# Causal multi-head attention with layer norm, projection and a gated MLP

A Trainium2 kernel in raw Bass, and a series of changes to it. Each change is traced through the code, then its result is given.

The kernel runs a prologue, one body per batch and an epilogue, each written out per engine. A body has 36 slots, nine steps for each of four head groups, and every slot has two halves. The tensor engine writes scores from `k_st` and `q_st` into three `st` banks, the scalar engine exponentiates them into `pexp`, the gpsimd engine masks the diagonals, and value products accumulate in `acc`. Projections, transposes and MLP products share four `ring` banks, handed over by `ring_ready` and `ring_free`. Query and key parts pass through `parts_dram` into the stacks, counted by `parts_out` and `stack_in`, and row maxima go through `mx_p` and `mT` into rows of `q_st`, counted by `mrow_in`.

## The inputs

The reference program's inputs, by name, type and shape:

~~~text
L0_attn_x: float32 [8, 1024, 256]
L0_attn_W_attn: float32 [256, 768]
L0_attn_b_attn: float32 [768]
L0_attn_W_proj: float32 [256, 256]
L0_attn_b_proj: float32 [256]
L0_ffn_w_gate: int32 [768, 256]
L0_ffn_w_up: int32 [768, 256]
L0_ffn_w_down: int32 [256, 768]
~~~

## The kernel

This version passes the check below. Parts that the changes do not touch are left out, as marked.

~~~python
import numpy as np
import concourse.bass as bass
from concourse import mybir
from contextlib import ExitStack
B, T, C, H, D, HID = 8, 1024, 256, 16, 16, 768
P = 128
TT = T // P
GROUPS, GH = 4, 4
STEPS = 9
MIXED = 2
CH = 512
PARTS = 3
MROW = PARTS * D
TROW = MROW
MAXROW = TROW + TT
FAR = 65504.0
SIDE = 64
LEAD = 12
NST, NRING, NSET = 3, 4, 3
STACK_LOADS = 12
QK_BITS = 5
QK_SCALE = 4.0 ** QK_BITS
M_UNIT = 32768.0
QSCALE = 1.0 / 127.0
OUT_BITS = 4
OUT_UNIT = 2.0 ** OUT_BITS
EPS = 1e-5
NEG = -3.0e38
BLOCKS = [[(0, 0)], [(0, 1), (0, 3)], [(0, 2), (1, 6)], [(1, 4)], [(1, 5), (1, 7)], [(1, 0)], [(1, 1)], [(1, 2)], [(1, 3)]]
ITEMS = ('BF', 'EA', 'FF', 'FF', 'AE', 'AF', 'EA', 'EF', 'BF')
def width(qc, kb):
    return (qc + 1) * CH - max(qc * CH, kb * P)
def placed(n):
    found, at = [], 0
    for qc, kb in BLOCKS[n]:
        found.append((qc, kb, at))
        at += width(qc, kb)
    assert at == CH
    return found
def diagonals(n):
    return [at for qc, kb, at in placed(n) if kb >= 4 * qc]
def value_blocks(n):
    return [(n, k) for k in range(len(BLOCKS[n])) if (n, k) != (MIXED, 1)] + [(MIXED, 1)] * (n == MIXED + 1)
# ... lines 44 to 57 left out
SEGMENTS = item_segments()
TASKS = {
# ... lines 60 to 96 left out
SLOTS = GROUPS * STEPS
PRO_LN = [("LNS", p) for p in range(4)] + [("LNR",)] + [("LNA", tt) for tt in range(TT)]
FRONT = sorted([e for e, found in SEGMENTS.items() if all(t < 4 for t, _, _, _ in found)],
               key=lambda e: any(p for _, _, _, p in SEGMENTS[e]))
BACK = [e for e in SEGMENTS if e not in FRONT]
AHEAD = [(s, h) for s in range(STEPS, LEAD) for h in range(2)]
PRO_IN = [("TX", 0, 0), ("TX", 1, 0), ("TX", 0, 1), ("TX", 1, 1)]
PRO_QD = [("QD", 0, 0, 0), ("QD", 1, 0, 0)]
BESIDE = ([("QK", 0, which, c) for which in range(2) for c in range(2)]
# ... lines 106 to 112 left out
def mx(items):
    return [("MX", s, h) for s, h in items]
PRO_MX = ([("QD", 0, 1, 0)] + mx(FRONT[:1]) + [("QD", 1, 1, 0)] + mx(FRONT[1:2])
          + beside(mx(FRONT[2:]), [("QD", which, p, 1) for which in range(2) for p in range(2)], 1)
          + beside(mx(BACK + AHEAD[:1]), BESIDE, 2) + [("MT", 0)] + mx(AHEAD[1:]))
PRO = PRO_LN + PRO_IN + PRO_QD + PRO_MX
SUBS = [t for t in PRO if t[0] in ("QD", "QK")]
def maxima_at(kind, slot, half):
    return [("MX", slot, half)] if has_max(kind, slot) else []
EPI = [("YT", 3, 1), ("FT", 2), ("FT", 3), ("FP", 2), ("FP", 3)]
END_FROM = 16
END_TASKS = {
# ... lines 125 to 141 left out
def of_next(task):
    return task[0] in ("LNS", "LNR", "LNA", "TX", "QK") or task in (("V", 0, 0), ("MT", 0))
# ... lines 144 to 151 left out
LAG = {
# ... lines 153 to 157 left out
PART_OF = {"HI": "UPU", "LO": "UPU", "FP_G": "FP", "FP_X": "FP"}
# ... lines 159 to 180 left out
ORDER = {"pro": PRO, "epi": EPI}
# ... lines 182 to 192 left out
    def at(self, kind, i, event):
        k = self.base[kind] + self.seen[kind].index(event) + 1
        return k + (i - 1) * self.each if kind == "mid" else k
# ... lines 196 to 204 left out
BANK = bank_uses()
HID_SCALE = 0.25 * OUT_UNIT * QSCALE ** 3
NEWTON = 3
SCALE_STEPS = 14
RSTD_STEPS = 2 + 4 * NEWTON
LN_EACH = 2 * TT + RSTD_STEPS
USES = [Tally(lambda k, t, b=b: [(t, name) for name in names_of(k, t) if BANK[k, t, name] == b])
        for b in range(NRING)]
BY = {name: Tally(lambda k, t, name=name: [t] if t[0] in name.split("+") else [])
# ... lines 214 to 217 left out
def last_max(kind, i, t):
    u = 0 if kind == "pro" else t[1] or GROUPS
    return kind, i, [e for e in ORDER[kind] if e[0] == "MX" and max_of(kind, 0, e[1])[0] == u][-1]
# ... lines 221 to 230 left out
def mt_before(kind, i, task):
    g = task[1]
    if g != 1:
        return kind, i, ("MT", (g - 1) % GROUPS)
    return body_before(kind, i) + (("MT", 0),)
# ... lines 236 to 244 left out
def stand(eng, sem):
    eng.sem_inc(sem, 1)
def build_program(nc, x, w_attn, b_attn, w_proj, b_proj, w_gate_t, w_up_t, w_down_t, rope_cos, rope_sin, out):
    fp32, bf16, fp16, i32 = mybir.dt.float32, mybir.dt.bfloat16, mybir.dt.float16, mybir.dt.int32
    ALU, ACT, AX = mybir.AluOpType, mybir.ActivationFunctionType, mybir.AxisListType
    parts_dram = nc.dram_tensor("parts_scratch", (2, 2, 2, P, T), fp16).ap()
    x_tiles = x.rearrange("b (t p) c -> b p t c", p=P)
    out_tiles = out.rearrange("b (t p) c -> b p t c", p=P)
    with ExitStack() as ctx:
        def sb(name, shape, dt):
            return ctx.enter_context(nc.sbuf_tensor(name, shape, dt))
        def sem(name):
            return ctx.enter_context(nc.semaphore(name))
# ... lines 258 to 287 left out
        xl1 = sb("xl1", [P, 2, CH], fp16)
        q_st = sb("q_st", [P, GROUPS, 2, T], fp16)
        k_st = sb("k_st", [P, GROUPS, 2, T], fp16)
        v_pad = sb("v_pad", [P, TT, H, D + 1], fp32)
        pexp = sb("pexp", [P, NSET * GH, CH], fp32)
        yT = sb("yT", [P, 2, CH], fp32)
        yn = sb("yn", [P, TT, C], fp32)
        ynT = sb("ynT", [P, 2, 2, 2, 2 * P], fp16)
        w_pr16 = sb("w_pr16", [P, 2, 2, C], fp16)
        yrec = sb("yrec", [P, 4, 4 * GH], fp32)
        mx_a = sb("mx_a", [P, 2, 2, 2, TT], fp32)
        mx_b = sb("mx_b", [P, 2, 2, 2, TT // 2], fp32)
        mx_p = sb("mx_p", [P, TT, GH, 2], fp16)
        mT = sb("mT", [2 * GH, T], fp16)
        hT = sb("hT", [P, 2, HID // P, CH], fp16)
        th = sb("th", [P, 2, CH], fp32)
        ga = sb("ga", [P, 2, CH], fp32)
        ups = sb("ups", [P, 2, CH], fp32)
        hf = sb("hf", [P, 2, CH], fp32)
        g2 = sb("g2", [P, TT, C], fp32)
        cosb = g2[:, 0, :].rearrange("p (a n) -> p a n", a=2)
        sinb = g2[:, 1, :].rearrange("p (a n) -> p a n", a=2)
        xo = sb("xo", [P, 2, 2, C], fp32)
        so = sb("so", [P, 2, 2 * C], fp32)
        q_rows, k_rows = (hf[:, u, :].bitcast(fp16) for u in range(2))
        w_top = sb("w_top", [P, 4], fp32)
# ... lines 314 to 329 left out
        st = ctx.enter_context(nc.psum_tensor("st", [P, NST, CH], fp32))
        ring = ctx.enter_context(nc.psum_tensor("ring", [P, NRING, CH], fp32))
        acc = ctx.enter_context(nc.psum_tensor("acc", [P, CH], fp32))
# ... lines 333 to 395 left out
        block = ctx.enter_context(nc.Block())
        def turn(eng, we, wo, cos, sin, tmp, chain, base=0, scale=None):
            for dst, a, b in ((tmp[0], we, cos), (tmp[1], wo, sin), (tmp[2], wo, cos), (tmp[3], we, sin)):
                if scale is None:
# ... lines 400 to 405 left out
            return eng.tensor_tensor(wo, tmp[2], tmp[3], ALU.add)
        def wide(part, which, kt, cols):
            return (w_wide[:, part, which, kt, :, :].rearrange("p q (a r d) -> p (q a) r d", a=2, d=D),
                    cols.rearrange("p (q o d) -> p q o d", o=1, d=D).broadcast_to([P, 4, 4, D]))
        def normalise(eng, tt):
            eng.tensor_scalar(xn[:, tt, :], xn[:, tt, :], lnv[:, tt, 0:1], rstd[:, tt:tt + 1],
                              ALU.subtract, ALU.mult).then_inc(xn_ready, 1)
# ... lines 413 to 436 left out
        def wait_ready(eng, kind, i, task, name=""):
            eng.wait_ge(ring_ready[bank(kind, task, name)], use(kind, i, task, name))
        def wait_done(eng, kind, i, task, name=""):
            eng.wait_ge(ring_free[bank(kind, task, name)], use(kind, i, task, name))
        def load_stack(eng, pause, i, g, which, stores):
            stack = (q_st, k_st)[which]
            eng.wait_ge(parts_out[which], 16 * stores)
            stand(eng, pause)
            wait(eng, st_ready, STEPS * GH * (4 * i + g - GROUPS + 1))
            rows = parts_dram[g // 2, which, :, 64 * (g % 2):64 * (g % 2) + 64, :]
            parted = rows.rearrange("s (p a d) n -> a s d p n", a=2, d=D)
            for a in range(2):
                for r, part in enumerate((0, 0, 1) if which == 0 else (0, 1, 0)):
                    eng.dma_start(stack[SIDE * a + D * r:SIDE * a + D * r + D, g, :, :], parted[a, part])\
                        .then_inc(stack_in[g], 16)
        def rows_of_maxima(eng, g, heads):
            for jj in heads:
                row = SIDE * (jj // 2) + MAXROW
                eng.dma_start(q_st[row:row + 2, g, jj % 2, :], mT[2 * jj:2 * jj + 2, :]).then_inc(mrow_in[g], 16)
        def run(engine, body, prologue, epilogue):
            prologue()
            body("first", 0)
            for i in range(1, B - 1):
                body("mid", i)
            body("last", B - 1)
            epilogue()
        w_raw = {
            "gate": hT[:, 0, :, :].rearrange("p m n -> p (m n)").bitcast(i32).rearrange("p (k n) -> p k n", k=2),
            "up": hT[:, 1, :, :].rearrange("p m n -> p (m n)").bitcast(i32).rearrange("p (k n) -> p k n", k=2),
            "down": yn[:, :, :].rearrange("p t c -> p (t c)")[:, 0:6 * C].bitcast(i32)
                .rearrange("p (k n) -> p k n", k=6),
        }
        @block.sync
        def _(sp):
            def store_parts(kind, i, hf_, which):
                for c in range(2):
                    if kind == "pro":
                        sp.wait_ge(sub_done, SUBS.index(("QK", hf_, which, c)) + 1)
                    else:
                        wait_done(sp, kind, i, ("QK", hf_, which, c))
                    stand(sp, sp_stand)
                sp.dma_start(parts_dram[hf_, which].rearrange("a p n -> p a n"),
                             parts[:, which, :, :]).then_inc(parts_out[which], 16)
            def load_stacks(i, g, stores):
                for which in range(2):
# ... lines 482 to 513 left out
            def task(kind, i, t):
                if t[0] == "QK":
                    _, hf_, which, c = t
                    if t == [u for u in BY["QK"].seen[kind] if u[1:3] == (hf_, which)][-1]:
                        store_parts(kind, i, hf_, which)
                        if hf_ == 0 and t == [u for u in BY["QK"].seen[kind] if u[1] == 0][-1]:
                            for g in range(2):
                                load_stacks(i + 1, g, 2 * i + 3)
                if t[0] == "MT":
                    store_maxima(kind, i, t[1])
                if t[0] == "FP":
                    store_out(kind, i, t)
                    if kind == "last" and t == ("FP", 3):
                        load_xo(i, 0)
                        load_xo(i, 1)
                    if t[1] < 2:
                        load_xo(own_batch(i, t), t[1] + 2)
            def prologue():
                sp.dma_start(w_qkv, w_attn.rearrange("(k p) n -> p k n", p=P)).then_inc(w_in["attn"], 16)
                for h in range(2):
                    sp.dma_start(xn[:, 4 * h:4 * h + 4, :], x_tiles[0][:, 4 * h:4 * h + 4, :]).then_inc(x_first[h], 16)
                sp.dma_start(b_four[:, :], b_attn[:, 0:2 * C].rearrange("o (t p) -> (o t) p", p=P)).then_inc(w_in["bias"], 16)
                sp.dma_start(cos_four[:, :], rope_cos[0:1, :].rearrange("o (t n) -> (o t) n", n=SIDE))\
                    .then_inc(w_in["rope_four"], 16)
                sp.dma_start(sin_four[:, :], rope_sin[0:1, :].rearrange("o (t n) -> (o t) n", n=SIDE))\
                    .then_inc(w_in["rope_four"], 16)
                sp.dma_start(cosb, rope_cos.rearrange("p (a n) -> p a n", a=2)).then_inc(w_in["rope"], 16)
                sp.dma_start(sinb, rope_sin.rearrange("p (a n) -> p a n", a=2)).then_inc(w_in["rope"], 16)
                sp.dma_start(w_pr[:, :, :], w_proj.rearrange("(k p) n -> p k n", p=P)).then_inc(w_in["proj"], 16)
                sp.dma_start(b_pr[:, :], b_proj.broadcast_to([P, C])).then_inc(w_in["rest"], 16)
                sp.dma_start(b_vc[:, :], b_attn[:, 2 * C:3 * C].rearrange("o (k p) -> p (o k)", p=P),
                             allow_slow_non_contiguous=True).then_inc(w_in["bias_v"], 16)
                sp.wait_ge(k_const, 5)
                lasting_rows(1, GROUPS, kr_in)
                sp.wait_ge(const_ready, 7)
                sp.dma_start(tri[64:P, :, :], tri[0:64, :, :]).then_inc(tri_in, 16)
                sp.dma_start(w_raw["gate"], w_gate_t.rearrange("(k p) n -> p k n", p=P)).then_inc(w_in["gate"], 16)
                sp.dma_start(w_raw["up"], w_up_t.rearrange("(k p) n -> p k n", p=P)).then_inc(w_in["up"], 16)
                sp.dma_start(w_raw["down"], w_down_t.rearrange("(k p) n -> p k n", p=P)).then_inc(w_in["down"], 16)
                sp.wait_ge(sub_done, SUBS.index(("QD", 1, 1, 1)) + 1)
                stand(sp, sp_stand)
                lasting_rows(0, 1, kc_in)
                store_parts("pro", 0, 0, 0)
                store_parts("pro", 0, 0, 1)
                load_stacks(0, 1, 1)
                store_parts("pro", 0, 1, 0)
                store_parts("pro", 0, 1, 1)
                wait_done(sp, "pro", 0, ("MT", 0))
                stand(sp, sp_stand)
                rows_of_maxima(sp, 0, (0, 1))
                for buf in range(2):
                    sp.sem_inc(o_out[buf], 16)
            def body(kind, i):
                for slot in range(SLOTS):
                    for half in range(2):
                        if half == 0 and slot == 0:
                            load_stacks(i, 2, 2 * i + 2)
                            if kind != "last":
                                wait_ready(sp, *body_before(kind, i), ("TX", 1, 0))
                                stand(sp, sp_stand)
                                load_x(i + 1)
                            if kind != "first":
                                load_xo(i - 1, 0)
                                load_xo(i - 1, 1)
                        if half == 0 and slot == 2:
                            load_stacks(i, 3, 2 * i + 2)
                        for t in parts_at("sync", kind, slot, half):
                            task(kind, i, t)
            def epilogue():
                for t in parts_of("sync", EPI):
                    task("epi", B, t)
                for buf in range(2):
                    sp.wait_ge(o_out[buf], 16 * (2 * B + 1))
            run(sp, body, prologue, epilogue)
        @block.tensor
        def _(pe):
            def take(kind, i, task, name=""):
                b = bank(kind, task, name)
                wait(pe, ring_free[b], use(kind, i, task, name) - 1)
                return ring[:, b, :], ring_ready[b]
            def scores(i, g, n, p):
                if n == 0 and p == 0:
                    pe.wait_ge(mrow_in[g], 16 * GH * (i + 1))
                    if (g, i) == (0, 0):
                        pe.wait_ge(kc_in, 64)
                for qc, kb, at in placed(n):
                    w = width(qc, kb)
                    q0 = (qc + 1) * CH - w
                    for a in range(2):
                        index = GH * (STEPS * (4 * i + g) + n) + 2 * p + a
                        if at == 0:
                            wait(pe, exp_done, index - NST + 1)
                        rows = slice(SIDE * a, SIDE * a + MAXROW + 2)
                        mm = nc.tensor.matmul(st[:, (GH * n + 2 * p + a) % NST, at:at + w],
                                              k_st[rows, g, p, kb * P:(kb + 1) * P],
                                              q_st[rows, g, p, q0:q0 + w], start=True, stop=True)
                        if at + w == CH:
                            mm.then_inc(st_ready, 1)
            def maxima(kind, i, slot, half):
                _, g, s = max_of(kind, i, slot)
# ... lines 614 to 616 left out
                if (s, half) == (0, 0) and (kind, g) != ("pro", 0):
                    batch_of = 0 if kind == "pro" else i + (slot + LEAD) // SLOTS
                    pe.wait_ge(stack_in[g], 16 * STACK_LOADS * (batch_of + (g > 0)))
                whole = (kind, g) == ("pro", 0)
                if (kind, s, half) == ("pro", 0, 0) and g == 1:
                    pe.wait_ge(kr_in, 64)
                at = 0
                for k, (t, k0, w, p) in enumerate(found):
                    for a in range(2):
# ... lines 626 to 633 left out
                        if not diag[0]:
                            mm.then_inc(ready, 1)
                    at += w
                if diag[0]:
                    n = len(found)
                    pitch = found[-1][2]
                    for h in range(2):
                        keys = P if whole and h == 0 else 64
                        first = pitch - P + 64 * h
                        for a in range(2):
# ... lines 644 to 647 left out
                            if h == 1:
                                mm.then_inc(ring_ready[b], 1)
            def values(i, g, n):
                unit = 4 * i + g
                if diagonals(n):
                    pe.wait_ge(tri_done, diag_count(unit, n))
                else:
                    pe.wait_ge(exp_done, GH * (STEPS * unit + n + 1))
                if n in (0, MIXED + 1):
                    wait(pe, acc_out, 2 * unit + (n > 0))
                found = value_blocks(n)
                for k, (m, block_) in enumerate(found):
                    qc, kb, at = placed(m)[block_]
                    w = width(qc, kb)
                    for j in range(GH):
                        mm = nc.tensor.matmul(acc[32 * j:32 * j + D + 1, CH - w:CH], v_pad[:, kb, GH * g + j, :],
                                              pexp[:, GH * (m % NSET) + j, at:at + w],
                                              start=k == 0 and n in (0, MIXED + 1),
                                              stop=k == len(found) - 1 and n in (MIXED, STEPS - 1))
                mm.then_inc(pv_done, 1)
            def products(dst, pairs):
                for k, (left, right) in enumerate(pairs):
                    mm = nc.tensor.matmul(dst, left, right, start=k == 0, stop=k == len(pairs) - 1)
                return mm
            def task(kind, i, t):
                if t[0] == "TX":
                    _, kt, c = t
                    pe.wait_ge(xn_ready, BY["LNA"].at(kind, i, [u for u in BY["LNA"].seen[kind] if u[1] // 4 == c][-1]))
                    dst, ready = take(kind, i, t)
                    for tt in range(4):
                        mm = nc.tensor.transpose(dst[:, tt * P:(tt + 1) * P],
                                                 xn[:, 4 * c + tt, kt * P:(kt + 1) * P], ident[:, :])
                    mm.then_inc(ready, 1)
                if t[0] == "QK":
                    _, hf_, which, c = t
# ... lines 683 to 688 left out
                    products(dst, [pair for kt in range(2)
                                   for pair in ((w16[:, 0, kt, cols], xh[:, kt, toks]), (w16[:, 0, kt, cols], xl[:, kt, toks]),
                                                (w16[:, 1, kt, cols], xh[:, kt, toks]))]).then_inc(ready, 1)
                if t[0] == "QD":
                    _, which, p, c = t
# ... lines 694 to 698 left out
                    products(dst, [pair for kt in range(2)
                                   for pair in ((high[kt], xh[:, kt, toks]), (high[kt], xl[:, kt, toks]),
                                                (low_[kt], xh[:, kt, toks]))]).then_inc(ready, 1)
                if t[0] == "V":
                    _, hf_, tq = t
                    dst, ready = take(kind, i, t)
                    cols = slice(2 * C + hf_ * P, 2 * C + hf_ * P + P)
                    for tt in range(4):
                        toks = slice((4 * tq + tt) * P, (4 * tq + tt + 1) * P)
                        mm = products(dst[:, tt * P:(tt + 1) * P],
                                      [pair for kt in range(2)
                                       for pair in ((xh[:, kt, toks], w16[:, 0, kt, cols]),
                                                    (xh[:, kt, toks], w16[:, 1, kt, cols]),
                                                    (xl[:, kt, toks], w16[:, 0, kt, cols]))])
                    mm.then_inc(ready, 1)
                if t[0] in ("UPG", "UPU"):
                    _, c, m = t
# ... lines 716 to 720 left out
                    products(dst, [(w[:, kt, m * P:(m + 1) * P], xpart[:, kt, 0:CH])
                                   for kt in range(2) for xpart in (high, low)]).then_inc(ready, 1)
                if t[0] == "DN":
                    c, tt = t[1:3]
# ... lines 725 to 727 left out
                    products(dst[:, 0:C], [(hT[:, low, m, tt * P:(tt + 1) * P], w_dn[:, m, :])
                                           for m in range(HID // P) for low in range(2)]).then_inc(ready, 1)
                if t[0] == "YT":
                    _, yg, qc = t
# ... lines 732 to 734 left out
                    for tt in range(4):
                        mm = nc.tensor.transpose(dst[:, tt * P:(tt + 1) * P], yT[:, qc, tt * P:(tt + 1) * P],
                                                 ident[:, :])
                    mm.then_inc(ready, 1)
                if t[0] == "FT":
                    tp = t[1]
# ... lines 741 to 747 left out
                    for kt in range(2):
                        for t2 in range(2):
                            mm = nc.tensor.transpose(dst[:, kt * 2 * P + t2 * P:kt * 2 * P + (t2 + 1) * P],
                                                     yn[:, 2 * tp + t2, kt * P:(kt + 1) * P], ident[:, :])
                    mm.then_inc(ready, 1)
                if t[0] == "FP":
                    tp = t[1]
                    wait_done(pe, kind, i, ("FT",) + t[1:])
                    dst, ready = take(kind, i, t)
                    for t2 in range(2):
                        toks = slice(t2 * P, (t2 + 1) * P)
                        mm = products(dst[:, t2 * C:(t2 + 1) * C],
                                      [pair for kt in range(2)
                                       for pair in ((ynT[:, tp % 2, 0, kt, toks], w_pr16[:, 0, kt, :]),
                                                    (ynT[:, tp % 2, 0, kt, toks], w_pr16[:, 1, kt, :]),
                                                    (ynT[:, tp % 2, 1, kt, toks], w_pr16[:, 0, kt, :]))])
                    mm.then_inc(ready, 1)
                if t[0] == "MT":
                    pe.wait_ge(mp_chain, 3 * BY["MT"].at(kind, i, t))
                    dst, ready = take(kind, i, t)
                    for tt in range(TT):
                        mm = nc.tensor.transpose(dst[0:2 * GH, :].bitcast(fp16)[:, tt * P:(tt + 1) * P],
                                                 mx_p[:, tt, :, :].rearrange("p j a -> p (j a)"), ident16[:, :])
                    mm.then_inc(ready, 1)
                if t[0] == "BP":
                    pe.wait_ge(bv_ready, 1)
                    pe.wait_ge(w_in["proj"], 16)
                    dst, ready = take(kind, i, t)
                    for kt in range(2):
                        mm = nc.tensor.matmul(dst[:, 0:C], bv_wide[:, kt, :], w_pr[:, kt, :], start=kt == 0, stop=kt == 1)
                    mm.then_inc(ready, 1)
            def prologue():
                pe.wait_ge(const_ready, 1)
                pe.wait_ge(scale_chain, 3)
                nc.tensor.transpose(st[0:4, 0, 0:P], w_top[:, :], ident[:, :]).then_inc(wmax_turned, 1)
                pe.wait_ge(scale_chain, 6)
                pe.wait_ge(ones_ready, 1)
                nc.tensor.matmul(st[:, 1, 0:4], ones4[:, :], diag4[:, :], start=True, stop=True)\
                    .then_inc(wmax_turned, 1)
                pe.wait_ge(b_turned, 1)
                nc.tensor.transpose(st[:, 2, 0:4], b_four[:, :], ident[0:4, 0:4]).then_inc(b_spread, 1)
                pe.wait_ge(pick_ready, 2)
                pe.wait_ge(b_dir_chain, 1)
                for p in range(2):
                    mm = nc.tensor.matmul(st[:, 1, 8 + 2 * p:10 + 2 * p], pick[:, p, :],
                                          b_qk[:, :].rearrange("p (w h) -> p w h", h=2)[:, :, 0], start=True, stop=True)
                mm.then_inc(b_spread, 1)
                for t in PRO_IN:
                    task("pro", 0, t)
                for t in PRO_QD:
                    pe.wait_ge(wide_high, 2 * t[1] + 2)
                    pe.wait_ge(wide_low, 2 * t[1] + 2)
                    task("pro", 0, t)
                pe.wait_ge(const_ready, 7)
                pe.wait_ge(tri_in, 16)
                for t in PRO_MX:
                    if t == ("MX",) + FRONT[0]:
                        pe.wait_ge(sub_done, SUBS.index(("QD", 1, 0, 0)) + 1)
                    if t == ("MX",) + FRONT[2]:
                        pe.wait_ge(sub_done, SUBS.index(("QD", 1, 1, 0)) + 1)
                    if t == ("MX",) + BACK[0]:
                        pe.wait_ge(sub_done, SUBS.index(("QD", 1, 1, 1)) + 1)
                    if t == ("V", 0, 0):
                        pe.wait_ge(w_high, 3)
                        pe.wait_ge(w_low, 3)
                    if t[0] == "MX":
                        maxima("pro", 0, t[1], t[2])
                    else:
                        task("pro", 0, t)
                pe.wait_ge(w_ready, 3)
                pe.wait_ge(pr_low, 1)
                wait_done(pe, "pro", 0, ("V", 0, 0))
            def body(kind, i):
                for slot in range(SLOTS):
                    g, n = divmod(slot, STEPS)
                    for half in range(2):
                        scores(i, g, n, half)
                        for m in maxima_at(kind, slot, half):
                            maxima(kind, i, m[1], m[2])
                        if half == 0:
                            for t in tasks_at(kind, slot):
                                task(kind, i, t)
                        elif slot > 0:
                            values(i, *divmod(slot - 1, STEPS))
                        elif kind != "first":
                            values(i - 1, GROUPS - 1, STEPS - 1)
# ... lines 834 to 839 left out
        def _(act):
            def exps(i, g, n, p):
                step = STEPS * (4 * i + g) + n
                if p == 0:
                    wait(act, pv_done, step - NSET + 1 + (n == MIXED + NSET))
                for j in (2 * p, 2 * p + 1):
                    act.wait_ge(st_ready, GH * step + j + 1)
                    nc.scalar.activation(pexp[:, GH * (n % NSET) + j, :], st[:, (GH * n + j) % NST, :], ACT.Exp,
                                         scale=1.0 / (QK_SCALE * np.sqrt(D))).then_inc(exp_done, 1)
            def copy_acc(i, g, qc):
                act.wait_ge(pv_done, STEPS * (4 * i + g) + (MIXED + 1 if qc == 0 else STEPS))
                nc.scalar.activation(yT[:, qc, :], acc[:, :], ACT.Copy).then_inc(acc_out, 1)
            def wait_th(kind, i, t):
                before = tanh_before(kind, i, t)
                if before:
                    wait_done(act, *before)
            def task(kind, i, t):
                b = bank(kind, t)
                src = ring[:, b, :]
                wait_ready(act, kind, i, t)
                if t[0] == "TX":
                    _, kt, c = t
                    if kind != "pro" and c == 1:
                        act.wait_ge(xc_done, 2 * (i + 1))
                    nc.scalar.activation(xh[:, kt, c * CH:(c + 1) * CH], src, ACT.Copy).then_inc(xh_ready, 1)
                if t[0] == "QD":
                    _, which, p, c = t
                    k = SUBS.index(t)
                    wait(act, sub_done, k - 1)
                    nc.scalar.activation(high_of[k % 2], src, ACT.Identity, scale=low[:, which:which + 1],
                                         bias=b_low[:, 2 * p + which:2 * p + which + 1]).then_inc(qd_high, 1)
                    nc.scalar.activation(full_of[k % 2], src, ACT.Identity,
                                         bias=b_dir[:, 2 * p + which:2 * p + which + 1]).then_inc(ring_free[b], 1)
                if t[0] == "QK":
                    _, hf_, which, c = t
                    bias = b_qk[:, 2 * which + hf_:2 * which + hf_ + 1]
                    if (kind, hf_) != ("pro", 0):
                        act.wait_ge(parts_out[which], 16 if kind == "pro" else 16 * (2 * i + 2 + hf_))
                    nc.scalar.activation(parts[:, which, 0, c * CH:(c + 1) * CH], src, ACT.Identity, bias=bias)\
                        .then_inc(qk_high, 1)
                    if kind == "pro":
                        k = SUBS.index(t)
                        wait(act, sub_done, k - 1)
                        nc.scalar.activation(full_of[k % 2], src, ACT.Identity, bias=bias).then_inc(ring_free[b], 1)
                if t[0] == "V":
                    _, hf_, tq = t
                    nc.scalar.activation(v_pad[:, 4 * tq:4 * tq + 4, 8 * hf_:8 * hf_ + 8, 0:D],
                                         src.rearrange("p (t h d) -> p t h d", t=4, d=D), ACT.Copy)\
                        .then_inc(ring_free[b], 1)
                if t[0] == "UPG":
                    wait_th(kind, i, t)
                    nc.scalar.activation(th[:, th_buffer(kind, t), :], src, ACT.Tanh, scale=0.5 * QSCALE)\
                        .then_inc(th_ready, 1)
                if t[0] == "UPU":
                    wait(act, h_full, BY["UPU"].at(kind, i, t) - 2)
                    nc.scalar.activation(ups[:, t[2] % 2, :], src, ACT.Copy, scale=HID_SCALE).then_inc(ring_free[b], 1)
                if t[0] == "DN":
                    wait_th(kind, i, t)
                    nc.scalar.activation(th[:, th_buffer(kind, t), 0:C], src[:, 0:C], ACT.Tanh, scale=1.0 / OUT_UNIT)\
                        .then_inc(th_ready, 1)
                if t[0] == "FT":
                    nc.scalar.activation(ynT[:, t[1] % 2, 0, :, :], src.rearrange("p (k n) -> p k n", k=2),
                                         ACT.Copy).then_inc(yt_high, 1)
                if t[0] == "FP":
                    act.wait_ge(o_ready, BY["FP"].at(kind, i, t))
                    nc.scalar.activation(so[:, t[1] % 2, :], src, ACT.Identity, scale=unit[:, 4:5])\
                        .then_inc(ring_free[b], 1)
                if t[0] == "MT":
                    if kind != "pro":
                        act.wait_ge(mrow_in[(t[1] - 1) % GROUPS], 16 * GH * (i + 1))
                    nc.scalar.activation(mT[:, :], src[0:2 * GH, :].bitcast(fp16), ACT.Copy)\
                        .then_inc(ring_free[b], 1)
            def prologue():
                act.dma_start(b_two[:, :], b_attn[:, 0:2 * C].rearrange("o (a n) -> (o a) n", a=2))\
                    .then_inc(w_in["bias_two"], 16)
                act.wait_ge(warm_ready, 1)
                nc.scalar.activation(warm[:, :], warm[:, :], ACT.Exp)
                for h in range(2):
                    act.wait_ge(x_first[h], 16)
                act.wait_ge(nb_ready, 1)
                for tt in range(TT):
                    nc.scalar.activation(xn[:, tt, :], xn[:, tt, :], ACT.Identity, scale=rstd[:, tt:tt + 1],
                                         bias=nb[:, tt:tt + 1]).then_inc(xn_ready, 1)
                for which in range(2):
                    cols = slice(which * C, which * C + C)
                    act.wait_ge(w_chain, 2 * which + 2)
                    nc.scalar.activation(w16[:, 0, :, cols], w_qkv[:, :, cols], ACT.Copy).then_inc(w_high, 1)
                    for kt in range(2):
                        dst, four = wide(0, which, kt, w_qkv[:, kt, which * C:which * C + SIDE])
                        nc.scalar.activation(dst, four, ACT.Copy).then_inc(wide_high, 1)
                    for kt in range(2):
                        task("pro", 0, ("TX", kt, which))
                act.wait_ge(scale_chain, SCALE_STEPS)
                nc.scalar.activation(w16[:, 0, :, 2 * C:3 * C], w_qkv[:, :, 2 * C:3 * C], ACT.Identity,
                                     scale=unit[:, 2:3]).then_inc(w_high, 1)
                for t in parts_of("scalar", PRO_QD + PRO_MX):
                    if t == ("QD",) + PRO_QD[0][1:]:
                        act.wait_ge(b_dir_chain, 3)
                    if t == ("V", 0, 0):
                        act.wait_ge(ones_ready, 3)
                    task("pro", 0, t)
                act.wait_ge(w_in["proj"], 16)
                nc.scalar.activation(w_pr16[:, 0, :, :], w_pr[:, :, :], ACT.Identity, scale=unit[:, 3:4])\
                    .then_inc(pr_high, 1)
                wait_done(act, "pro", 0, ("MT", 0))
                stand(act, act_stand)
                rows_of_maxima(act, 0, (2, 3))
                act.wait_ge(sub_done, len(SUBS))
            def body(kind, i):
                for slot in range(SLOTS):
                    g, n = divmod(slot, STEPS)
                    for half in range(2):
                        exps(i, g, n, half)
                        if half == 0 and n == 1 and (g > 0 or kind != "first"):
                            copy_acc(i if g else i - 1, (g - 1) % GROUPS, 1)
                        if half == 0 and n == MIXED + 2:
                            copy_acc(i, g, 0)
                        for t in parts_at("scalar", kind, slot, half):
                            task(kind, i, t)
# ... lines 959 to 965 left out
        def _(dve):
# ... lines 967 to 979 left out
                    at = 0
                    for t, k0, w, heads in parts_of_bank:
                        hs = slice(heads[0], heads[-1] + 1)
                        dst = mx_b[:, par, a, hs, t - 4:t - 3] if k0 else mx_a[:, par, a, hs, t:t + 1]
                        src = ring[:, b, at:at + len(heads) * w].rearrange("p (s w) -> p s w", w=w)
                        top_ = nc.vector.reduce_max(dst, src, AX.X)
                        at += len(heads) * w
                    top_.then_inc(ring_free[b], 1)
            def split_maxima(kind, i, t):
                par = t[1] % 2
                base = 3 * (BY["MT"].at(kind, i, t) - 1)
                m = mx_a[:, par, :, :, :]
                m_t = m.rearrange("p a j t -> p t (a j)")
                wait_done(dve, *last_max(kind, i, t), 1)
                nc.vector.tensor_tensor(m[:, :, :, 4:8], m[:, :, :, 4:8], mx_b[:, par, :, :, :], ALU.max)\
                    .then_inc(mp_chain, 1)
                dve.wait_ge(mp_chain, base + 1)
                if kind != "pro":
                    wait_ready(dve, *mt_before(kind, i, t))
                nc.vector.tensor_scalar(mx_p[:, :, :, 0], m_t, -1.0 / M_UNIT, None, ALU.mult).then_inc(mp_chain, 1)
                dve.wait_ge(mp_chain, base + 2)
                nc.vector.scalar_tensor_tensor(out=mx_p[:, :, :, 1], in0=m_t, scalar=-1.0 / M_UNIT,
                                               in1=mx_p[:, :, :, 0], op0=ALU.mult,
                                               op1=ALU.subtract).then_inc(mp_chain, 1)
            def stats(kind, i, p):
                if p == 0 and kind != "pro":
                    dve.wait_ge(x_in, 16 * ln_number(kind, i))
                if p % 2 == 0 and kind == "pro":
                    dve.wait_ge(x_first[p // 2], 16)
                for tt in (2 * p, 2 * p + 1):
                    nc.vector.bn_stats(ln6[:, tt, :], xn[:, tt, :]).then_inc(ln_chain, 1)
                dve.wait_ge(ln_chain, LN_EACH * ln_number(kind, i) + 4 * p + 2)
                stand(dve, dve_stand)
                for tt in (2 * p, 2 * p + 1):
                    nc.vector.bn_aggr(lnv[:, tt, :], ln6[:, tt, :]).then_inc(ln_chain, 1)
            def task(kind, i, t):
                if t[0] == "LNS":
# ... lines 1017 to 1033 left out
                if t[0] == "UPG":
                    dve.wait_ge(th_ready, BY["UPG+DN"].at(kind, i, t))
                    wait(dve, h_full, BY["UPG"].at(kind, i, t) - 2)
                    nc.vector.scalar_tensor_tensor(out=ga[:, t[2] % 2, :], in0=th[:, th_buffer(kind, t), :], scalar=1.0,
                                                   in1=src, op0=ALU.add, op1=ALU.mult).then_inc(ring_free[b], 1)
                if t[0] == "DN":
                    c, tt = t[1:3]
# ... lines 1041 to 1063 left out
                if t[0] == "BP":
                    dve.wait_ge(w_in["rest"], 16)
                    wait_ready(dve, kind, i, t)
                    nc.vector.tensor_tensor(b_pr[:, :], b_pr[:, :], src[:, 0:C], ALU.add).then_inc(bp_chain, 1)
                    dve.wait_ge(bp_chain, 1)
                    nc.vector.tensor_scalar(b_pr[:, :], b_pr[:, :], 1.0 / OUT_UNIT, None, ALU.mult)\
# ... lines 1070 to 1192 left out
            def body(kind, i):
                for slot in range(SLOTS):
                    for half in range(2):
                        for m in maxima_at(kind, slot, half):
                            max_take(kind, i, m[1], m[2])
                        if half == 0 and slot + 1 < SLOTS:
                            for t in tasks_at(kind, slot + 1):
                                if t[0] == "MT":
                                    split_maxima(kind, i, t)
                        for t in parts_at("vector", kind, slot, half):
                            task(kind, i, t)
# ... lines 1204 to 1231 left out
        def _(pool):
            def mask(i, g, n):
                pool.wait_ge(exp_done, GH * (STEPS * (4 * i + g) + n + 1))
                stand(pool, pool_stand)
                for at in diagonals(n):
                    t = pexp[:, GH * (n % NSET):GH * (n % NSET) + GH, at:at + P]
                    nc.gpsimd.affine_select(out=t, in_=t, compare_op=ALU.is_ge, fill=0.0, base=0,
                                            pattern=[[0, GH], [1, P]], channel_multiplier=-1).then_inc(tri_done, 1)
            def task(kind, i, t):
                if t[0] == "LNR":
# ... lines 1242 to 1246 left out
                if t[0] == "XC":
# ... lines 1248 to 1252 left out
                    dst, src = ((xh1, xh), (xl1, xl))[t[1]]
                    nc.gpsimd.tensor_copy(dst[:, :, :], src[:, :, CH:T]).then_inc(xc_done, 1)
                if t[0] == "UPU":
                    _, c, m = t
# ... lines 1257 to 1371 left out
            def body(kind, i):
                for slot in range(SLOTS):
                    for half in range(2):
                        if half == 0 and (slot > 0 or kind != "first"):
                            before = slot - 1 if slot else SLOTS - 1
                            g, n = divmod(before, STEPS)
                            if diagonals(n):
                                mask(i if slot else i - 1, g, n)
                        for t in parts_at("gpsimd", kind, slot, half):
                            task(kind, i, t)
# ... lines 1382 to 1385 left out
_OUT = ((B, T, C), "float32")
def kernel(**inputs):
# ... lines 1388 to 1392 left out
    tables = {n: np.ascontiguousarray(np.broadcast_to(np.tile(f(angle).astype(np.float32).reshape(1, -1), (1, 2)),
# ... lines 1394 to 1408 left out
    for name, a in arrays.items():
        a = np.ascontiguousarray(a)
        maps[f"in_{name}"] = a
        args.append(nc.dram_tensor(f"in_{name}", a.shape, _mybir.dt.from_np(a.dtype), kind="ExternalInput").ap())
    shape, dtype = _OUT
    out = nc.dram_tensor("out_0", shape, _mybir.dt.from_np(np.dtype(dtype)), kind="ExternalOutput").ap()
# ... lines 1415 to 1418 left out
~~~

## The check

Each version is built for the chip and then run in the instruction-level simulator with its race detector on. The run must end, and the outputs must be finite and agree with the reference within bounds. A version can fail by a data race (a PSUM bank conflict among them), a semaphore race, a deadlock, NaN or inf, wrong values, a read of memory that it has not written, or a refusal by the build. The simulator fills memory that was never written with NaN and refuses most reads of bytes that still belong to an earlier tile.

## Change 1, to the kernel above

~~~diff
--- before.py
+++ after.py
@@ -297,8 +297,8 @@
         yrec = sb("yrec", [P, 4, 4 * GH], fp32)
         mx_a = sb("mx_a", [P, 2, 2, 2, TT], fp32)
         mx_b = sb("mx_b", [P, 2, 2, 2, TT // 2], fp32)
-        mx_p = sb("mx_p", [P, TT, GH, 2], fp16)
-        mT = sb("mT", [2 * GH, T], fp16)
+        mx_p = sb("mx_p", [P, GH, 2, TT], fp16)
+        mT = sb("mT", [2 * GH * TT, P], fp16)
         hT = sb("hT", [P, 2, HID // P, CH], fp16)
         th = sb("th", [P, 2, CH], fp32)
         ga = sb("ga", [P, 2, CH], fp32)
@@ -452,7 +452,10 @@
         def rows_of_maxima(eng, g, heads):
             for jj in heads:
                 row = SIDE * (jj // 2) + MAXROW
-                eng.dma_start(q_st[row:row + 2, g, jj % 2, :], mT[2 * jj:2 * jj + 2, :]).then_inc(mrow_in[g], 16)
+                for part in range(2):
+                    first = (2 * jj + part) * TT
+                    eng.dma_start(q_st[row + part:row + part + 1, g, jj % 2, :].rearrange("o (t n) -> o t n", t=TT),
+                                  mT[first:first + TT, :]).then_inc(mrow_in[g], 16)
         def run(engine, body, prologue, epilogue):
             prologue()
             body("first", 0)
@@ -593,7 +596,7 @@
                 return ring[:, b, :], ring_ready[b]
             def scores(i, g, n, p):
                 if n == 0 and p == 0:
-                    pe.wait_ge(mrow_in[g], 16 * GH * (i + 1))
+                    pe.wait_ge(mrow_in[g], 16 * 2 * GH * (i + 1))
                     if (g, i) == (0, 0):
                         pe.wait_ge(kc_in, 64)
                 for qc, kb, at in placed(n):
@@ -666,8 +669,9 @@
                                               stop=k == len(found) - 1 and n in (MIXED, STEPS - 1))
                 mm.then_inc(pv_done, 1)
             def products(dst, pairs):
-                for k, (left, right) in enumerate(pairs):
-                    mm = nc.tensor.matmul(dst, left, right, start=k == 0, stop=k == len(pairs) - 1)
+                for hh in range(2):
+                    for k, (left, right) in enumerate(pairs):
+                        mm = nc.tensor.matmul(dst, left[64*hh:64*hh+64], right[64*hh:64*hh+64], start=k == 0 and hh==0, stop=k == len(pairs) - 1 and hh==1)
                 return mm
             def task(kind, i, t):
                 if t[0] == "TX":
@@ -765,10 +769,8 @@
                 if t[0] == "MT":
                     pe.wait_ge(mp_chain, 3 * BY["MT"].at(kind, i, t))
                     dst, ready = take(kind, i, t)
-                    for tt in range(TT):
-                        mm = nc.tensor.transpose(dst[0:2 * GH, :].bitcast(fp16)[:, tt * P:(tt + 1) * P],
-                                                 mx_p[:, tt, :, :].rearrange("p j a -> p (j a)"), ident16[:, :])
-                    mm.then_inc(ready, 1)
+                    nc.tensor.transpose(dst[0:2 * GH * TT, :].bitcast(fp16)[:, 0:P],
+                                        mx_p[:, :, :, :].rearrange("p j a t -> p (j a t)"), ident16[:, :]).then_inc(ready, 1)
                 if t[0] == "BP":
                     pe.wait_ge(bv_ready, 1)
                     pe.wait_ge(w_in["proj"], 16)
@@ -906,8 +908,8 @@
                         .then_inc(ring_free[b], 1)
                 if t[0] == "MT":
                     if kind != "pro":
-                        act.wait_ge(mrow_in[(t[1] - 1) % GROUPS], 16 * GH * (i + 1))
-                    nc.scalar.activation(mT[:, :], src[0:2 * GH, :].bitcast(fp16), ACT.Copy)\
+                        act.wait_ge(mrow_in[(t[1] - 1) % GROUPS], 16 * 2 * GH * (i + 1))
+                    nc.scalar.activation(mT[:, :], src[0:2 * GH * TT, :].bitcast(fp16)[:, 0:P], ACT.Copy)\
                         .then_inc(ring_free[b], 1)
             def prologue():
                 act.dma_start(b_two[:, :], b_attn[:, 0:2 * C].rearrange("o (a n) -> (o a) n", a=2))\
@@ -989,17 +991,17 @@
                 par = t[1] % 2
                 base = 3 * (BY["MT"].at(kind, i, t) - 1)
                 m = mx_a[:, par, :, :, :]
-                m_t = m.rearrange("p a j t -> p t (a j)")
+                m_t = m.rearrange("p a j t -> p (a j) t")
                 wait_done(dve, *last_max(kind, i, t), 1)
                 nc.vector.tensor_tensor(m[:, :, :, 4:8], m[:, :, :, 4:8], mx_b[:, par, :, :, :], ALU.max)\
                     .then_inc(mp_chain, 1)
                 dve.wait_ge(mp_chain, base + 1)
                 if kind != "pro":
                     wait_ready(dve, *mt_before(kind, i, t))
-                nc.vector.tensor_scalar(mx_p[:, :, :, 0], m_t, -1.0 / M_UNIT, None, ALU.mult).then_inc(mp_chain, 1)
+                nc.vector.tensor_scalar(mx_p[:, :, 0, :], m_t, -1.0 / M_UNIT, None, ALU.mult).then_inc(mp_chain, 1)
                 dve.wait_ge(mp_chain, base + 2)
-                nc.vector.scalar_tensor_tensor(out=mx_p[:, :, :, 1], in0=m_t, scalar=-1.0 / M_UNIT,
-                                               in1=mx_p[:, :, :, 0], op0=ALU.mult,
+                nc.vector.scalar_tensor_tensor(out=mx_p[:, :, 1, :], in0=m_t, scalar=-1.0 / M_UNIT,
+                                               in1=mx_p[:, :, 0, :], op0=ALU.mult,
                                                op1=ALU.subtract).then_inc(mp_chain, 1)
             def stats(kind, i, p):
                 if p == 0 and kind != "pro":
~~~

The change packs the maxima so that one transpose fills a 64-row `mT`, sends each head's two rows by separate DMAs with doubled `mrow_in` waits, and splits every contraction in `products` into two 64-partition halves. Two things are to be checked: whether the matmuls of both halves in `products` may write one PSUM region in succession, and whether the `mrow_in[g]` waits equal the increments of `rows_of_maxima`.

`products` now issues every pair on partitions 0-63 for `hh == 0`, then every pair on partitions 64-127 for `hh == 1`, all into the same `dst`. The first caller is the `QD` task of `PRO_QD`: three pairs for each of two `kt`, so six matmuls from the row tile at 0 and then six from the row tile at 64. `take` hands out one `ring` bank of 512 fp32 columns. The loop has no wait between the sixth and the seventh matmul, and the single `.then_inc(ready, 1)` sits on the twelfth.

The Trainium skill's PSUM page says that different row tiles may not access one bank at the same time, that software must order them, and that such writes raise a collision error from four fp32 columns upward. `start` and `stop` set accumulation only, so the seventh matmul's write races the sixth's in that bank.

`rows_of_maxima` posts 2 x 16 per head. The prologue sends heads `(0, 1)` and `(2, 3)` of group 0, giving 128, which equals `16 * 2 * GH * (i + 1)` at `i == 0`. That count agrees; the PSUM writes remain unordered.

Verdict: it fails with a data race.

Result: the version failed with a data race.

~~~text
PsumBankConflict: PSUM bank conflict (core 0): PE WRITE(ring) and the earlier PE WRITE(ring) both use PSUM bank 3, partitions 0-31, and nothing orders them: the earlier instruction is PE instruction #27 and engine PE is only synchronized with PE instructions through #13. PSUM collision: two Tensor Engine matmuls from different row tiles (stationary operands at SBUF partitions 0 and 64, tiling mode 64x128) write the same PSUM bank quadrant (partitions 0-127 and 0-127) without ordering. The PE array runs different row tiles of one tiling mode concurrently; on trn2 this is NRT error 1004 (PSUM_COLLISION) at 4 or more fp32 columns per matmul and silently wrong sums at 1-2 columns. Order the two with a semaphore wait, or put them on different banks. (neuron-cc's scheduler fences such pairs, in a pass concourse does not run; Tile serializes the accesses to each PSUM bank.)
[cut]
~~~

## Change 2, to the kernel above

~~~diff
--- before.py
+++ after.py
@@ -11,13 +11,14 @@
 CH = 512
 PARTS = 3
 MROW = PARTS * D
+LOW_ROW = (2, 1)
 TROW = MROW
 MAXROW = TROW + TT
 FAR = 65504.0
 SIDE = 64
 LEAD = 12
 NST, NRING, NSET = 3, 4, 3
-STACK_LOADS = 12
+STACK_LOADS = 4
 QK_BITS = 5
 QK_SCALE = 4.0 ** QK_BITS
 M_UNIT = 32768.0
@@ -297,8 +298,8 @@
         yrec = sb("yrec", [P, 4, 4 * GH], fp32)
         mx_a = sb("mx_a", [P, 2, 2, 2, TT], fp32)
         mx_b = sb("mx_b", [P, 2, 2, 2, TT // 2], fp32)
-        mx_p = sb("mx_p", [P, TT, GH, 2], fp16)
-        mT = sb("mT", [2 * GH, T], fp16)
+        mx_p = sb("mx_p", [P, GH, 2, TT], fp16)
+        mT = sb("mT", [2 * GH * TT, P], fp16)
         hT = sb("hT", [P, 2, HID // P, CH], fp16)
         th = sb("th", [P, 2, CH], fp32)
         ga = sb("ga", [P, 2, CH], fp32)
@@ -452,7 +453,10 @@
         def rows_of_maxima(eng, g, heads):
             for jj in heads:
                 row = SIDE * (jj // 2) + MAXROW
-                eng.dma_start(q_st[row:row + 2, g, jj % 2, :], mT[2 * jj:2 * jj + 2, :]).then_inc(mrow_in[g], 16)
+                for part in range(2):
+                    first = (2 * jj + part) * TT
+                    eng.dma_start(q_st[row + part:row + part + 1, g, jj % 2, :].rearrange("o (t n) -> o t n", t=TT),
+                                  mT[first:first + TT, :]).then_inc(mrow_in[g], 16)
         def run(engine, body, prologue, epilogue):
             prologue()
             body("first", 0)
@@ -593,7 +597,7 @@
                 return ring[:, b, :], ring_ready[b]
             def scores(i, g, n, p):
                 if n == 0 and p == 0:
-                    pe.wait_ge(mrow_in[g], 16 * GH * (i + 1))
+                    pe.wait_ge(mrow_in[g], 16 * 2 * GH * (i + 1))
                     if (g, i) == (0, 0):
                         pe.wait_ge(kc_in, 64)
                 for qc, kb, at in placed(n):
@@ -765,10 +769,8 @@
                 if t[0] == "MT":
                     pe.wait_ge(mp_chain, 3 * BY["MT"].at(kind, i, t))
                     dst, ready = take(kind, i, t)
-                    for tt in range(TT):
-                        mm = nc.tensor.transpose(dst[0:2 * GH, :].bitcast(fp16)[:, tt * P:(tt + 1) * P],
-                                                 mx_p[:, tt, :, :].rearrange("p j a -> p (j a)"), ident16[:, :])
-                    mm.then_inc(ready, 1)
+                    nc.tensor.transpose(dst[0:2 * GH * TT, :].bitcast(fp16)[:, 0:P],
+                                        mx_p[:, :, :, :].rearrange("p j a t -> p (j a t)"), ident16[:, :]).then_inc(ready, 1)
                 if t[0] == "BP":
                     pe.wait_ge(bv_ready, 1)
                     pe.wait_ge(w_in["proj"], 16)
@@ -906,8 +908,8 @@
                         .then_inc(ring_free[b], 1)
                 if t[0] == "MT":
                     if kind != "pro":
-                        act.wait_ge(mrow_in[(t[1] - 1) % GROUPS], 16 * GH * (i + 1))
-                    nc.scalar.activation(mT[:, :], src[0:2 * GH, :].bitcast(fp16), ACT.Copy)\
+                        act.wait_ge(mrow_in[(t[1] - 1) % GROUPS], 16 * 2 * GH * (i + 1))
+                    nc.scalar.activation(mT[:, :], src[0:2 * GH * TT, :].bitcast(fp16)[:, 0:P], ACT.Copy)\
                         .then_inc(ring_free[b], 1)
             def prologue():
                 act.dma_start(b_two[:, :], b_attn[:, 0:2 * C].rearrange("o (a n) -> (o a) n", a=2))\
@@ -989,17 +991,17 @@
                 par = t[1] % 2
                 base = 3 * (BY["MT"].at(kind, i, t) - 1)
                 m = mx_a[:, par, :, :, :]
-                m_t = m.rearrange("p a j t -> p t (a j)")
+                m_t = m.rearrange("p a j t -> p (a j) t")
                 wait_done(dve, *last_max(kind, i, t), 1)
                 nc.vector.tensor_tensor(m[:, :, :, 4:8], m[:, :, :, 4:8], mx_b[:, par, :, :, :], ALU.max)\
                     .then_inc(mp_chain, 1)
                 dve.wait_ge(mp_chain, base + 1)
                 if kind != "pro":
                     wait_ready(dve, *mt_before(kind, i, t))
-                nc.vector.tensor_scalar(mx_p[:, :, :, 0], m_t, -1.0 / M_UNIT, None, ALU.mult).then_inc(mp_chain, 1)
+                nc.vector.tensor_scalar(mx_p[:, :, 0, :], m_t, -1.0 / M_UNIT, None, ALU.mult).then_inc(mp_chain, 1)
                 dve.wait_ge(mp_chain, base + 2)
-                nc.vector.scalar_tensor_tensor(out=mx_p[:, :, :, 1], in0=m_t, scalar=-1.0 / M_UNIT,
-                                               in1=mx_p[:, :, :, 0], op0=ALU.mult,
+                nc.vector.scalar_tensor_tensor(out=mx_p[:, :, 1, :], in0=m_t, scalar=-1.0 / M_UNIT,
+                                               in1=mx_p[:, :, 0, :], op0=ALU.mult,
                                                op1=ALU.subtract).then_inc(mp_chain, 1)
             def stats(kind, i, p):
                 if p == 0 and kind != "pro":
~~~

The change packs the maxima so that one transpose fills a 64-row `mT`, sends each head's two rows by separate DMAs with doubled `mrow_in` waits, lowers `STACK_LOADS` to 4 and adds `LOW_ROW`. Two things are to be checked: whether `mT` row `(2 * jj + part) * TT` begins the part that `q_st` expects, and whether the `stack_in[g]` wait in `maxima` covers every DMA that `load_stack` issues.

`mx_p` is `[P, GH, 2, TT]`, and the transpose flattens it by `"p j a t -> p (j a t)"`, so output row 16j + 8a + t holds head j, part a, token tile t. `m_t` orders heads as `(a j)`, which is `jj` with side `jj // 2` and index `jj % 2`. `first = (2 * jj + part) * TT` is 16jj + 8part, and the eight rows from there go to consecutive 128-column runs of `q_st` row `row + part`. The row index is right.

`load_stack` loops over two `a` and three parts, and each of its six DMAs adds 16 to `stack_in[g]`. One stack posts 96, and the query and key stacks together post 192. With `STACK_LOADS = 4`, `maxima` for group 1 in the prologue waits for 16 * 4 * (0 + 1) = 64.

The Trainium skill's DMA page says that a DMA's 16 is reached by separate engine completions, and that DMAs in flight on one semaphore can fill a count together. Several mixtures of the twelve loads reach 64, so the wait identifies no finished load, and the tensor engine may go on while stack rows are still arriving.

Verdict: it fails with a semaphore race.

Result: the version failed with a semaphore race.

~~~text
SemaphoreRace: PE (I-1609) waits for semaphore $158 stack_in1 >= 64, which can be met by SP (I-91) (incremented it to 16), SP (I-92) (incremented it to 32), SP (I-93) (incremented it to 48), SP (I-94) (incremented it to 64) and also by SP (I-101) (incremented it to 144), SP (I-102) (incremented it to 160), SP (I-103) (incremented it to 176), SP (I-104) (incremented it to 192): on hardware the wait may pass after either.
~~~

## Change 3, to the kernel above

~~~diff
--- before.py
+++ after.py
@@ -297,8 +297,8 @@
         yrec = sb("yrec", [P, 4, 4 * GH], fp32)
         mx_a = sb("mx_a", [P, 2, 2, 2, TT], fp32)
         mx_b = sb("mx_b", [P, 2, 2, 2, TT // 2], fp32)
-        mx_p = sb("mx_p", [P, TT, GH, 2], fp16)
-        mT = sb("mT", [2 * GH, T], fp16)
+        mx_p = sb("mx_p", [P, GH, 2, TT], fp16)
+        mT = sb("mT", [2 * GH * TT, P], fp16)
         hT = sb("hT", [P, 2, HID // P, CH], fp16)
         th = sb("th", [P, 2, CH], fp32)
         ga = sb("ga", [P, 2, CH], fp32)
@@ -452,7 +452,10 @@
         def rows_of_maxima(eng, g, heads):
             for jj in heads:
                 row = SIDE * (jj // 2) + MAXROW
-                eng.dma_start(q_st[row:row + 2, g, jj % 2, :], mT[2 * jj:2 * jj + 2, :]).then_inc(mrow_in[g], 16)
+                for part in range(2):
+                    first = (2 * jj + part) * TT
+                    eng.dma_start(q_st[row + part:row + part + 1, g, jj % 2, :].rearrange("o (t n) -> o t n", t=TT),
+                                  mT[first:first + TT, :]).then_inc(mrow_in[g], 16)
         def run(engine, body, prologue, epilogue):
             prologue()
             body("first", 0)
@@ -593,7 +596,7 @@
                 return ring[:, b, :], ring_ready[b]
             def scores(i, g, n, p):
                 if n == 0 and p == 0:
-                    pe.wait_ge(mrow_in[g], 16 * GH * (i + 1))
+                    pe.wait_ge(mrow_in[g], 16 * 2 * GH * (i + 1))
                     if (g, i) == (0, 0):
                         pe.wait_ge(kc_in, 64)
                 for qc, kb, at in placed(n):
@@ -765,10 +768,8 @@
                 if t[0] == "MT":
                     pe.wait_ge(mp_chain, 3 * BY["MT"].at(kind, i, t))
                     dst, ready = take(kind, i, t)
-                    for tt in range(TT):
-                        mm = nc.tensor.transpose(dst[0:2 * GH, :].bitcast(fp16)[:, tt * P:(tt + 1) * P],
-                                                 mx_p[:, tt, :, :].rearrange("p j a -> p (j a)"), ident16[:, :])
-                    mm.then_inc(ready, 1)
+                    nc.tensor.transpose(dst[0:2 * GH * TT, :].bitcast(fp16)[:, 0:P],
+                                        mx_p[:, :, :, :].rearrange("p j a t -> p (j a t)"), ident16[:, :]).then_inc(ready, 1)
                 if t[0] == "BP":
                     pe.wait_ge(bv_ready, 1)
                     pe.wait_ge(w_in["proj"], 16)
@@ -874,7 +875,7 @@
                     _, hf_, which, c = t
                     bias = b_qk[:, 2 * which + hf_:2 * which + hf_ + 1]
                     if (kind, hf_) != ("pro", 0):
-                        act.wait_ge(parts_out[which], 16 if kind == "pro" else 16 * (2 * i + 2 + hf_))
+                        act.wait_ge(parts_out[which], 32 if kind == "pro" else 32 * (2 * i + 2 + hf_))
                     nc.scalar.activation(parts[:, which, 0, c * CH:(c + 1) * CH], src, ACT.Identity, bias=bias)\
                         .then_inc(qk_high, 1)
                     if kind == "pro":
@@ -907,7 +908,7 @@
                 if t[0] == "MT":
                     if kind != "pro":
                         act.wait_ge(mrow_in[(t[1] - 1) % GROUPS], 16 * GH * (i + 1))
-                    nc.scalar.activation(mT[:, :], src[0:2 * GH, :].bitcast(fp16), ACT.Copy)\
+                    nc.scalar.activation(mT[:, :], src[0:2 * GH * TT, :].bitcast(fp16)[:, 0:P], ACT.Copy)\
                         .then_inc(ring_free[b], 1)
             def prologue():
                 act.dma_start(b_two[:, :], b_attn[:, 0:2 * C].rearrange("o (a n) -> (o a) n", a=2))\
@@ -943,7 +944,7 @@
                     .then_inc(pr_high, 1)
                 wait_done(act, "pro", 0, ("MT", 0))
                 stand(act, act_stand)
-                rows_of_maxima(act, 0, (2, 3))
+                rows_of_maxima(act, 0, (1,))
                 act.wait_ge(sub_done, len(SUBS))
             def body(kind, i):
                 for slot in range(SLOTS):
@@ -989,17 +990,17 @@
                 par = t[1] % 2
                 base = 3 * (BY["MT"].at(kind, i, t) - 1)
                 m = mx_a[:, par, :, :, :]
-                m_t = m.rearrange("p a j t -> p t (a j)")
+                m_t = m.rearrange("p a j t -> p (a j) t")
                 wait_done(dve, *last_max(kind, i, t), 1)
                 nc.vector.tensor_tensor(m[:, :, :, 4:8], m[:, :, :, 4:8], mx_b[:, par, :, :, :], ALU.max)\
                     .then_inc(mp_chain, 1)
                 dve.wait_ge(mp_chain, base + 1)
                 if kind != "pro":
                     wait_ready(dve, *mt_before(kind, i, t))
-                nc.vector.tensor_scalar(mx_p[:, :, :, 0], m_t, -1.0 / M_UNIT, None, ALU.mult).then_inc(mp_chain, 1)
+                nc.vector.tensor_scalar(mx_p[:, :, 0, :], m_t, -1.0 / M_UNIT, None, ALU.mult).then_inc(mp_chain, 1)
                 dve.wait_ge(mp_chain, base + 2)
-                nc.vector.scalar_tensor_tensor(out=mx_p[:, :, :, 1], in0=m_t, scalar=-1.0 / M_UNIT,
-                                               in1=mx_p[:, :, :, 0], op0=ALU.mult,
+                nc.vector.scalar_tensor_tensor(out=mx_p[:, :, 1, :], in0=m_t, scalar=-1.0 / M_UNIT,
+                                               in1=mx_p[:, :, 0, :], op0=ALU.mult,
                                                op1=ALU.subtract).then_inc(mp_chain, 1)
             def stats(kind, i, p):
                 if p == 0 and kind != "pro":
~~~

The change packs the maxima for one transpose into a 64-row `mT`, splits the row DMAs, doubles the `parts_out` thresholds of the `QK` task and the `mrow_in` wait in `scores`, and gives the scalar prologue head 1. Two things are to be checked: whether `store_parts` posts the `parts_out[which]` counts that the `QK` task awaits, and whether the prologue's `rows_of_maxima` calls cover all heads and reach the `mrow_in[0]` threshold.

`store_parts` issues one DMA per call, with `.then_inc(parts_out[which], 16)`. In the sync prologue `store_parts("pro", 0, 0, 0)` brings `parts_out[0]` to 16, and the next 16 come from `store_parts("pro", 0, 1, 0)`. The scalar `QK` task with `hf_ == 1` and `which == 0` now waits for 32 before it drains its `ring` bank.

That second store first waits for `sub_done` to reach `SUBS.index(("QK", hf_, which, c)) + 1` with `hf_ == 1`, a count that includes the very `QK` task the scalar engine is holding. Scalar waits for the store, the store waits for the subtraction, and `wait(act, sub_done, k - 1)` before each reuse of `full_of[k % 2]` shows that the subtraction reads what scalar has yet to write. The undrained bank gets no `ring_free`, so the tensor engine stops in `take` as well.

The prologue calls now send heads `(0, 1)` and `(1,)`: head 1 twice, heads 2 and 3 never. They post 3 x 2 x 16 = 96, while `scores` needs 128 on `mrow_in[0]`. This short count would leave `scores` waiting too, but scalar's `rows_of_maxima` stands after the `PRO_MX` tasks, so the circle closes first.

Verdict: it deadlocks.

Result: the version deadlocked.

~~~text
DeadlockException: Deadlock detected!
simulate(): machine quiescent with 58 timeline(s) still parked — deadlock:
  core 0 I-106: parked on SemWait { wait: SyncWait { sync_type: semaphore, id: 130, ant_name: Some("sub_done"), wait_mode: sem_ge_imm, wait_value: Some(13), wait_reg: None }, receive_overhead_ns: 0 }
  core 0 I-14509: parked on SemWait { wait: SyncWait { sync_type: semaphore, id: 155, ant_name: Some("q_parts_out"), wait_mode: sem_ge_imm, wait_value: Some(32), wait_reg: None }, receive_overhead_ns: 8 }
  core 0 I-14511: parked on DeviceAcquire { device: Engine { engine: Activation, component: WAIT_STAGE }, role: OTHER, parts: DeviceParts { mask: 65535, mode: 0 } }
  core 0 I-14513: parked on DeviceAcquire { device: Engine { engine: Activation, component: WAIT_STAGE }, role: OTHER, parts: DeviceParts { mask: 65535, mode: 0 } }
[cut]
~~~

## Change 4, to the kernel above

~~~diff
--- before.py
+++ after.py
@@ -297,8 +297,8 @@
         yrec = sb("yrec", [P, 4, 4 * GH], fp32)
         mx_a = sb("mx_a", [P, 2, 2, 2, TT], fp32)
         mx_b = sb("mx_b", [P, 2, 2, 2, TT // 2], fp32)
-        mx_p = sb("mx_p", [P, TT, GH, 2], fp16)
-        mT = sb("mT", [2 * GH, T], fp16)
+        mx_p = sb("mx_p", [P, GH, 2, TT], fp16)
+        mT = sb("mT", [2 * GH * TT, P], fp16)
         hT = sb("hT", [P, 2, HID // P, CH], fp16)
         th = sb("th", [P, 2, CH], fp32)
         ga = sb("ga", [P, 2, CH], fp32)
@@ -452,7 +452,10 @@
         def rows_of_maxima(eng, g, heads):
             for jj in heads:
                 row = SIDE * (jj // 2) + MAXROW
-                eng.dma_start(q_st[row:row + 2, g, jj % 2, :], mT[2 * jj:2 * jj + 2, :]).then_inc(mrow_in[g], 16)
+                for part in range(2):
+                    first = (2 * jj + part) * TT
+                    eng.dma_start(q_st[row + part:row + part + 1, g, jj % 2, :].rearrange("o (t n) -> o t n", t=TT),
+                                  mT[first:first + TT, :]).then_inc(mrow_in[g], 16)
         def run(engine, body, prologue, epilogue):
             prologue()
             body("first", 0)
@@ -593,7 +596,7 @@
                 return ring[:, b, :], ring_ready[b]
             def scores(i, g, n, p):
                 if n == 0 and p == 0:
-                    pe.wait_ge(mrow_in[g], 16 * GH * (i + 1))
+                    pe.wait_ge(mrow_in[g], 16 * 2 * GH * (i + 1))
                     if (g, i) == (0, 0):
                         pe.wait_ge(kc_in, 64)
                 for qc, kb, at in placed(n):
@@ -765,10 +768,8 @@
                 if t[0] == "MT":
                     pe.wait_ge(mp_chain, 3 * BY["MT"].at(kind, i, t))
                     dst, ready = take(kind, i, t)
-                    for tt in range(TT):
-                        mm = nc.tensor.transpose(dst[0:2 * GH, :].bitcast(fp16)[:, tt * P:(tt + 1) * P],
-                                                 mx_p[:, tt, :, :].rearrange("p j a -> p (j a)"), ident16[:, :])
-                    mm.then_inc(ready, 1)
+                    nc.tensor.transpose(dst[0:2 * GH * TT, :].bitcast(fp16)[:, 0:P],
+                                        mx_p[:, :, :, :].rearrange("p j a t -> p (j a t)"), ident16[:, :]).then_inc(ready, 1)
                 if t[0] == "BP":
                     pe.wait_ge(bv_ready, 1)
                     pe.wait_ge(w_in["proj"], 16)
@@ -906,8 +907,8 @@
                         .then_inc(ring_free[b], 1)
                 if t[0] == "MT":
                     if kind != "pro":
-                        act.wait_ge(mrow_in[(t[1] - 1) % GROUPS], 16 * GH * (i + 1))
-                    nc.scalar.activation(mT[:, :], src[0:2 * GH, :].bitcast(fp16), ACT.Copy)\
+                        act.wait_ge(mrow_in[(t[1] - 1) % GROUPS], 16 * 2 * GH * (i + 1))
+                    nc.scalar.activation(mT[:, :], src[0:2 * GH * TT, :].bitcast(fp16)[:, 0:P], ACT.Copy)\
                         .then_inc(ring_free[b], 1)
             def prologue():
                 act.dma_start(b_two[:, :], b_attn[:, 0:2 * C].rearrange("o (a n) -> (o a) n", a=2))\
@@ -989,17 +990,17 @@
                 par = t[1] % 2
                 base = 3 * (BY["MT"].at(kind, i, t) - 1)
                 m = mx_a[:, par, :, :, :]
-                m_t = m.rearrange("p a j t -> p t (a j)")
+                m_t = m.rearrange("p a j t -> p (a j) t")
                 wait_done(dve, *last_max(kind, i, t), 1)
                 nc.vector.tensor_tensor(m[:, :, :, 4:8], m[:, :, :, 4:8], mx_b[:, par, :, :, :], ALU.max)\
                     .then_inc(mp_chain, 1)
                 dve.wait_ge(mp_chain, base + 1)
                 if kind != "pro":
                     wait_ready(dve, *mt_before(kind, i, t))
-                nc.vector.tensor_scalar(mx_p[:, :, :, 0], m_t, -1.0 / M_UNIT, None, ALU.mult).then_inc(mp_chain, 1)
+                nc.vector.tensor_scalar(mx_p[:, :, 0, :], m_t, -1.0 / M_UNIT, None, ALU.mult).then_inc(mp_chain, 1)
                 dve.wait_ge(mp_chain, base + 2)
-                nc.vector.scalar_tensor_tensor(out=mx_p[:, :, :, 1], in0=m_t, scalar=-1.0 / M_UNIT,
-                                               in1=mx_p[:, :, :, 0], op0=ALU.mult,
+                nc.vector.scalar_tensor_tensor(out=mx_p[:, :, 1, :], in0=m_t, scalar=-1.0 / M_UNIT,
+                                               in1=mx_p[:, :, 0, :], op0=ALU.mult,
                                                op1=ALU.subtract).then_inc(mp_chain, 1)
             def stats(kind, i, p):
                 if p == 0 and kind != "pro":
~~~

The change reorders `mx_p` so that one transpose fills a 64-row `mT`, and sends each head's two rows to `q_st` by separate DMAs, with doubled `mrow_in` waits. Two things are to be checked: whether `mT` rows from `(2 * jj + part) * TT` hold that head's part in token-tile order, and whether both `mrow_in` waits equal the increments of all `rows_of_maxima` DMAs for a group.

`mx_p` is `[P, GH, 2, TT]`, and the transpose reads it as `"p j a t -> p (j a t)"`, so `mT` row 16j + 8a + t holds head j, part a, tile t, with 128 tokens along the row. `m_t` runs heads as `(a j)`, matching side `jj // 2` and index `jj % 2` in `q_st`. `first` is 16jj + 8part, and its eight rows fill runs 0 to 7 of row `row + part`, in tile order. The last index is 16 * 3 + 8 + 7 = 63, inside the 64 rows that the scalar copy fills.

`rows_of_maxima` posts 16 for each of two parts, so a group's four heads post 8 x 16 = 128 per batch. In the prologue sync sends heads `(0, 1)` and scalar `(2, 3)`, 64 each. `scores` waits for `16 * 2 * GH * (i + 1)`, 128 at batch 0, the full total.

Outside the prologue, the `MT` copy into `mT` waits for the same formula on group `(t[1] - 1) % GROUPS`, so the preceding group's eight DMAs have finished reading `mT`. `mx_p` is rewritten only after `wait_ready` on the preceding transpose. Both waits are met only by complete sets.

Verdict: it passes the check.

Result: the version passed the check.
